# A change to a kernel

A Trainium2 kernel in raw Bass. Each change is traced through the code before it is run; then its result is given, and at the end why.

## The inputs

From the reference program:

~~~python
kernel_name = 'mk_seq_preln_d1_jaxref_r8_d3a063'
~~~

The reference program's inputs, by name, type and shape:

~~~text
L0_attn_hidden_states: float32 [16, 256, 128]
L0_attn_attn_norm_w: float32 [128]
L0_attn_Wq: float32 [128, 64]
L0_attn_Wk: float32 [128, 64]
L0_attn_Wv: float32 [128, 128]
L0_attn_Wg: float32 [128, 128]
L0_attn_Wgk1: float32 [128, 16]
L0_attn_Wgk2: float32 [16, 64]
L0_attn_bgk2: float32 [64]
L0_attn_gnorm_w: float32 [32]
L0_attn_Wo: float32 [128, 128]
L0_attn_mlp_norm_w: float32 [128]
L0_attn_W_gate: float32 [128, 352]
L0_attn_W_up: float32 [128, 352]
L0_attn_W_down: float32 [352, 128]
L0_ffn_ew: float32 [6, 3]
L0_ffn_act_w: float32 [6]
L0_ffn_We: float32 [20, 128, 128]
L0_ffn_be: float32 [20, 128]
L0_ffn_Wq: float32 [6, 128, 128]
L0_ffn_Wk: float32 [6, 128, 128]
L0_ffn_Wv: float32 [6, 128, 128]
L0_ffn_Wo: float32 [6, 128, 128]
L0_ffn_ln_g: float32 [128]
L0_ffn_ln_b: float32 [128]
~~~

## The kernel

This version passes the check below. Parts that the changes do not touch are left out, as marked.

~~~python
from contextlib import ExitStack
import numpy as np
import concourse.bass as bass
from concourse import mybir
ALU = mybir.AluOpType
ACT = mybir.ActivationFunctionType
AX_X = mybir.AxisListType.X
F32 = mybir.dt.float32
F32R = mybir.dt.float32r
BF16 = mybir.dt.bfloat16
U32 = mybir.dt.uint32
P = 128
D = 128
BATCH, T = 16, 256
TILES = BATCH * T // P
LN_EPS, RMS_EPS, FFN_LN_EPS = 1e-5, 1e-6, 1e-6
GH, DK, DV, CHUNK = 4, 16, 32, 64
QK = GH * DK
GATE_NORM = 16.0
RANK = 16
MLP = 352
MT = 3
MROWS = [128, 128, MLP - 256]
TPI = 4
TOK = TPI * P
ITERS = TILES // TPI
BPI = TOK // T
NODES, MAX_PREV, EDGES = 6, 5, 20
H, DH = 8, 16
PAIRS = H // 2
KT = T // P
LIVE = 8
GROUPS = BATCH // LIVE
STEPS = NODES * LIVE * GROUPS
VW = 32
GCOL = 4
JH = H // 2
HALF = P // 2
PARTS = 3
KROWS = PARTS * DH
MROW = 3
MCOLS = 2 * MROW * JH
# ... lines 43 to 48 stand in the diff
RING = ((4, 5), (0, 1), (2, 6))
ORDER = (("x", 0), ("s", 0), ("s", 1), ("x", 1), ("x", 2), ("s", 2), ("x", 3), ("s", 3))
IN, OUT = 3, 7
EARLY = 3
TAILS = {8: ITERS - 2, 12: ITERS - 1}
K_HI, Q_LO, K_LO, Q_HI = range(4)
def graph():
    out, at = [], 0
    for c in range(NODES):
        n = min(c + 1, MAX_PREV)
        s = c - n
        out.append(dict(e=(at + n - 1, at, at + n // 2), src=(c - 1, s, s + n // 2)))
        at += n
    return out
GRAPH = graph()
LOGS = "natural_log_exp_and_others"
def mlp_bank(m, j):
    first = 4 if isinstance(j, int) and j == ITERS - 1 else 6
    return first + (0, 1, 0, 0, 1, 1, 0, 1)[m]
def fold_bank(c):
    return (3, 0, 3, 0, 3, 7)[c]
class Event:
    def __init__(self, sem, place, events):
        self.sem, self.place, self.events = sem, place, events
    def at(self, n):
        return n * self.events + self.place
C_ID, C_CUM, C_MASK, C_MEAN, C_HEAD, C_STATE, C_SIGN, C_END = 0, 128, 256, 768, 896, 900, 1028, 1029
def constants():
    c = np.zeros((P, C_END), np.float32)
# ... lines 78 to 88 left out
def build(nc, a, consts, out):
    ds = bass.ds
    with ExitStack() as ctx:
# ... lines 92 to 107 left out
        xall = sb("xall", [P, TILES, D])
# ... lines 109 to 115 left out
        eps_col = sb("eps_col", [P, 1])
# ... lines 117 to 123 left out
        lng = sb("lng", [P, 2, D])
# ... lines 125 to 131 left out
        mxp = [sb(f"mxp{n}", [P, KT, 2, MROW, JH], BF16) for n in range(2)]
# ... lines 133 to 138 left out
        def carver():
            at = [0]
            def carve(*dims, rows=P):
                n = int(np.prod(dims))
                v = region[0:rows, at[0]:at[0] + n]
                at[0] += n
                assert at[0] <= UW, at[0]
                if len(dims) == 2:
                    v = v.rearrange("p (a b) -> p a b", a=dims[0])
                elif len(dims) == 3:
                    v = v.rearrange("p (a b c) -> p a b c", a=dims[0], b=dims[1])
                return v
            return carve, at
        carve, used = carver()
# ... lines 153 to 170 left out
        sq = carve(TOK)
# ... lines 172 to 183 left out
        rt = carve(2, TPI)
        ss = carve(TPI)
        ve2 = carve(TPI)
        rr2 = carve(TPI)
        rt2 = carve(TPI)
        first_end = used[0]
        carve, used = carver()
        used[0] = later
        wgk1 = carve(RANK)
        wgk1T = carve(P, rows=RANK)
        wgk2 = carve(QK, rows=RANK)
        assert used[0] <= until
        wqkv_raw = xT[:, 0:3 * NODES * D].rearrange("p (j c n) -> p j c n", j=3, c=NODES)
        wo_raw = xT[:, 18 * D:24 * D].rearrange("p (c n) -> p c n", c=NODES)
        weT = xT[:, 24 * D:30 * D].rearrange("p (b n) -> p b n", b=2)
        be_rows = xT[0:EDGES, 30 * D:31 * D]
        used[0] = first_end
        we_raw = carve(EDGES, D)
        wqk = carve(2 * NODES, D).rearrange("p (j c) n -> p j c n", j=2)
        carve, used = carver()
        probT = [carve(KT * H, T) for _ in range(2)]
        rec = carve(KT * H)
        ctxc = carve(T)
        ctxT = carve(T)
        fy = [carve(KT, D) for _ in range(FYS)]
        fyn = carve(KT, D)
        fst = carve(KT, 6)
        fag = carve(KT, 2)
# ... lines 212 to 217 stand in the diff
        mx = [carve(KT * 2 * JH) for _ in range(2)]
        mrest = carve(KT * 2 * JH)
        x1n = carve(TPI, D)
        st2 = carve(TPI, 6)
        mv2 = carve(TPI, 2)
        ve3 = carve(TPI)
        rr3 = carve(TPI)
        rt3 = carve(TPI)
        def names(text):
            return {n: sem(n) for n in text.split()}
        def chain(name, events):
            one, events = sem(name), events.split()
            return {e: Event(one, k + 1, len(events)) for k, e in enumerate(events)}
        L = names("x_first x_half x_in const_in wa_in gk_in wo_in mlp_in cols_in nodew_in wout_in scal_in ln_in")
        S = names("wa_ok we_t we_c fold_ps fold_ok be_c "
                  "bias_w wz_ok am0 pads_ok eps_ok one_ok ones_ok heads_ok scaled_ok prep_d")
        A = names("xn_ok h_ok hT_ps hT_ok z_ps b_ps eb_ok qkp_ps qke_ok qbd_ok "
                  "v_ps v_ok g_ps eg_ok sg_ok keT_ps keT_ok kv_ps am_ok "
                  "n_ok nT_ps nT_ok gate_ps up_ps eg2_ok si_ok hid_ok y_ps res_ok x1_ok xn2_ok "
                  "xT_ps xT_ok t1_ok xa_ok")
        B = names("qk_ps v_ps2 qk_ok hi_ok lo_ok vals_ok s_ps max_ok mhi_ok mrest_ok mmid_ok mlo_ok mt_ps mt_ok x_ps exp_ok pv_ok "
                  "node_ok vones off_ok out_ok out_stored last_stored")
        A.update(chain("ln1", "bn1 mv1 ve_ok rl ra rb rc rstd1_ok"))
        A.update(chain("rms2", "ve2_ok r2l r2a r2b r2c rstd2_ok"))
        A.update(chain("ln2", "bn2 mv2 ve3_ok r3l r3a r3b r3c rstd3_ok"))
        B.update(chain("fsum", "fin_read fbn fag_ok"))
        B.update(chain("fin", "frl fra frb frc frd fr_ok fnb_ok fyn_ok"))
        B.update(chain("fout", "fg_ok"))
        A.update(chain("logsig", "zb_ok za_ok e_ok l_ok gl_ok"))
        A.update(chain("state", "kvs_ok s2m_ok s2_ok s3m_ok s3_ok"))
        A.update(chain("outs", "o_ps o_ok"))
        A.update(chain("heads", "sq_ok ms_ps msl_ok rstd_ok u_ok at_ps x2_ok ss_ok"))
# ... lines 250 to 255 stand in the diff
        x_d = a["L0_attn_hidden_states"].rearrange("b t d -> (b t) d").rearrange("(n p) d -> p n d", p=P)
        out_d = out.rearrange("b t d -> (b t) d").rearrange("(n t p) d -> n p t d", t=KT, p=P)
        def col(v):
            return v.rearrange("(d a) -> d a", a=1)
        def slots(eng, body, prepare={}):
            for n in range(-1, 3):
                body(*(m if m >= 0 else None for m in (n + 1, n, n - 1, n - 2)))
                if n in prepare:
                    prepare[n]()
            with eng.Fori(3, ITERS - 1) as n:
                body(n + 1, n, n - 1, n - 2)
            for n in range(ITERS - 1, ITERS + 2):
                body(*(m if m < ITERS else None for m in (n + 1, n, n - 1, n - 2)))
                if n in prepare:
                    prepare[n]()
        class Step:
            def __init__(self, n):
                self.n = n
                self.c, self.lb = n % (NODES * LIVE) // LIVE, n % LIVE
                self.f = n // (NODES * LIVE) * LIVE + self.lb
                self.last = self.c == NODES - 1
            def nodes(self):
                whole, rest = divmod(self.n, NODES * LIVE)
                return whole * (NODES - 1) * LIVE + min(rest + 1, (NODES - 1) * LIVE)
            def uses(self, ring):
                return self.n // ring + 1
        def late(j):
            if j is None or isinstance(j, int) and (j == 0 or j == ITERS - 1):
                return None
            return j - 1
        def at_slot(t, behind):
            return Step(t - behind) if 0 <= t - behind < STEPS else None
        def node_slots(body):
            for t in range(EARLY, STEPS + W_AT):
# ... lines 290 to 309 left out
        def update(bb, c):
            at = (bb * KT + c // 2) * D
# ... lines 312 to 318 left out
        def final_root(eng, z):
            f = z.f
            eng.wait_ge(B["fra"].sem, B["fra"].at(f))
            eng.tensor_tensor(frt[:, 0, :], fr, fr, ALU.mult)
            eng.tensor_scalar(frt[:, 1, :], fr, 1.5, None, ALU.mult)
            eng.tensor_scalar(fmean, fag[:, :, 0], -1.0, None, ALU.mult)
            eng.tensor_scalar(frt[:, 2, :], fag[:, :, 1], FFN_LN_EPS, -0.5, ALU.add, ALU.mult).then_inc(B["frb"].sem, 1)
            eng.wait_ge(B["frb"].sem, B["frb"].at(f))
            eng.tensor_tensor(frt[:, 0, :], frt[:, 0, :], frt[:, 2, :], ALU.mult).then_inc(B["frc"].sem, 1)
            eng.wait_ge(B["frc"].sem, B["frc"].at(f))
            eng.tensor_tensor(frt[:, 0, :], frt[:, 0, :], fr, ALU.mult).then_inc(B["frd"].sem, 1)
            eng.wait_ge(B["frd"].sem, B["frd"].at(f))
            eng.tensor_tensor(fr, frt[:, 0, :], frt[:, 1, :], ALU.add).then_inc(B["fr_ok"].sem, 1)
            eng.wait_ge(B["fr_ok"].sem, B["fr_ok"].at(f))
            eng.tensor_tensor(fmean, fmean, fr, ALU.mult).then_inc(B["fnb_ok"].sem, 1)
        def final_scale(eng, w):
            f = w.f
            tiles = xall[:, ds(f * KT, KT), :]
            eng.wait_ge(B["fyn_ok"].sem, B["fyn_ok"].at(f))
            eng.tensor_tensor(fyn, fyn, lng[:, 0:1, :].to_broadcast([P, KT, D]), ALU.mult).then_inc(B["fg_ok"].sem, 1)
            eng.wait_ge(B["fg_ok"].sem, B["fg_ok"].at(f))
            eng.tensor_tensor(tiles, fyn, tiles, ALU.add).then_inc(B["out_ok"], 1)
        def by_sync(n):
            ends = [at_slot(n + M_AT, k) for k in (W_AT, V_AT)]
            return any(e is not None and e.last for e in ends)
# ... lines 344 to 358 left out
        def _(sp):
            sp.dma_start(xall[:, 0:TPI, :], x_d[:, 0:TPI, :]).then_inc(L["x_first"], 16)
            sp.dma_start(cst[:, :], consts).then_inc(L["const_in"], 16)
            sp.dma_start(wa[:, 0:QK], a["L0_attn_Wq"]).then_inc(L["wa_in"], 16)
            sp.dma_start(wa[:, QK:2 * QK], a["L0_attn_Wk"]).then_inc(L["wa_in"], 16)
            sp.dma_start(wa[:, 2 * QK:2 * QK + D], a["L0_attn_Wv"]).then_inc(L["wa_in"], 16)
            sp.dma_start(wa[:, 2 * QK + D:], a["L0_attn_Wg"]).then_inc(L["wa_in"], 16)
            sp.dma_start(wo[:, :], a["L0_attn_Wo"]).then_inc(L["wo_in"], 16)
            sp.dma_start(wgu[:, 0, :], a["L0_attn_W_gate"]).then_inc(L["mlp_in"], 16)
            sp.dma_start(wgu[:, 1, :], a["L0_attn_W_up"]).then_inc(L["mlp_in"], 16)
            sp.dma_start(wd[:, 0:2, :], a["L0_attn_W_down"][0:256, :].rearrange("(m p) d -> p m d", p=P)).then_inc(L["mlp_in"], 16)
            sp.dma_start(wd[0:MROWS[2], 2, :], a["L0_attn_W_down"][256:MLP, :]).then_inc(L["mlp_in"], 16)
            sp.dma_start(xall[:, TPI:TILES // 2, :], x_d[:, TPI:TILES // 2, :]).then_inc(L["x_half"], 16)
            sp.dma_start(be_rows, a["L0_ffn_be"]).then_inc(L["nodew_in"], 16)
            sp.dma_start(we_raw, a["L0_ffn_We"].rearrange("e d n -> d e n")).then_inc(L["nodew_in"], 16)
            for j, w in enumerate(("Wq", "Wk", "Wv")):
                sp.dma_start(wqkv_raw[:, j, :, :], a["L0_ffn_" + w].rearrange("c d n -> d c n")).then_inc(L["nodew_in"], 16)
            sp.dma_start(wo_raw, a["L0_ffn_Wo"].rearrange("c d n -> d c n")).then_inc(L["nodew_in"], 16)
            sp.dma_start(xall[:, TILES // 2:, :], x_d[:, TILES // 2:, :]).then_inc(L["x_in"], 16)
            for h in range(H):
                at = VW * (h % GCOL) + DH * (h // GCOL)
                sp.dma_start(w_out[at:at + DH, :, :], a["L0_ffn_Wo"][:, DH * h:DH * h + DH, :].rearrange("c d n -> d c n")).then_inc(L["wout_in"], 16)
            def stack(a):
                r, old = a.n % STACKS, at_slot(a.n, STACKS)
                if old is not None:
                    sp.wait_ge(B["x_ps"], old.n * UNITS + UNITS)
                for blk, (k, q) in enumerate(((K_HI, Q_HI), (K_HI, Q_LO), (K_LO, Q_HI))):
                    if blk == 0:
                        sp.wait_ge(B["hi_ok"], a.n + 1)
                    if blk == 1:
                        sp.wait_ge(B["lo_ok"], a.n + 1)
                    for s in range(2):
                        to = HALF * s + DH * blk
                        sp.dma_start(st[r][to:to + DH, :, :].bitcast(F32),
                                     hl[a.n % 2][HALF * s:HALF * s + HALF, k:q + 1:q - k, :].bitcast(F32))\
                            .then_inc(stacked[r], 16)
            def phase(t, a, s, m, x, d, z, w, v):
                if m is not None and by_sync(m.n):
                    maxima_rows(sp, m)
                if a is not None:
                    stack(a)
# ... lines 400 to 408 stand in the diff
            for n in range(2):
                pool.memset(mst[n][:, :, :], 0.0).then_inc(S["ones_ok"], 1)
            pool.dma_start(scal[:, 0:18], a["L0_ffn_ew"].rearrange("a b -> (a b)").partition_broadcast(P)).then_inc(L["scal_in"], 16)
            pool.dma_start(scal[:, 18:24], a["L0_ffn_act_w"].partition_broadcast(P)).then_inc(L["scal_in"], 16)
            pool.dma_start(lng[:, 0, :], a["L0_ffn_ln_g"].partition_broadcast(P)).then_inc(L["ln_in"], 16)
            pool.dma_start(lng[:, 1, :], a["L0_ffn_ln_b"].partition_broadcast(P)).then_inc(L["ln_in"], 16)
            pool.memset(eps_col[:, :], RMS_EPS).then_inc(S["eps_ok"], 1)
            pool.memset(one_col[:, :], 1.0).then_inc(S["one_ok"], 1)
            pool.memset(qbd, 0.0).then_inc(S["pads_ok"], 1)
            pool.memset(keT, 0.0).then_inc(S["pads_ok"], 1)
            pool.memset(kvs, 0.0).then_inc(S["pads_ok"], 1)
            pool.memset(am, 0.0).then_inc(S["am0"], 1)
            pool.wait_ge(L["const_in"], 16)
            pool.tensor_copy(identb[:, :], ident).then_inc(S["ones_ok"], 1)
            def first(f, i, k, j):
                if k is not None:
                    pool.wait_ge(A["sg_ok"], k + 1)
                    pool.wait_ge(A["o_ok"].sem, A["o_ok"].at(k))
                    pool.tensor_tensor(osb, osb, sg, ALU.mult).then_inc(A["t1_ok"], 1)
                if i is not None:
                    if k is not None:
                        pool.wait_ge(A["x2_ok"].sem, A["x2_ok"].at(k))
                    pool.wait_ge(A["h_ok"], i + 1)
                    pool.tensor_tensor(xn, hh, xs.unsqueeze(2).to_broadcast([P, TPI, D]), ALU.mult).then_inc(A["xn_ok"], 1)
                if f is None and i is None and k is not None:
                    split(stages(0)[1])
                if k is not None:
                    pool.wait_ge(A["rstd2_ok"].sem, A["rstd2_ok"].at(k))
                    pool.tensor_tensor(nn, x2, rr2.unsqueeze(2).to_broadcast([P, TPI, D]), ALU.mult).then_inc(A["n_ok"], 1)
                if k is not None:
                    tiles = xall[:, ds(TPI * k, TPI), :]
                    pool.tensor_tensor(tiles, x2, tiles, ALU.add).then_inc(A["res_ok"], 1)
                if i is not None:
                    for c, (got, scaled, did) in ((1, ("kvs_ok", "s2m_ok", "s2_ok")), (2, ("s2_ok", "s3m_ok", "s3_ok"))):
# ... lines 443 to 447 left out
                        n = pool.tensor_tensor(kvs[:, :, c, :], carried, kvs[:, :, c, :], ALU.add)
# ... lines 449 to 460 left out
            def last_offset(z):
                tiles = xall[:, ds(z.f * KT, KT), :]
                pool.wait_ge(A["xn2_ok"], ITERS)
                pool.tensor_tensor(tiles, tiles, lng[:, 1:2, :].to_broadcast([P, KT, D]), ALU.add).then_inc(B["off_ok"], 1)
            def split_maxima(m):
# ... lines 466 to 469 left out
                flat = mx[m.n % 2].rearrange("p (t s j) -> p t s j", t=KT, s=2)
                rest = mrest.rearrange("p (t s j) -> p t s j", t=KT, s=2)
                hi, mid, low = (mxp[m.n % 2][:, :, :, i, :] for i in range(MROW))
                one = one_col[:, :].unsqueeze(2).unsqueeze(3).to_broadcast([P, KT, 2, JH])
                pool.tensor_tensor(hi, flat, one, ALU.mult).then_inc(B["mhi_ok"], 1)
                pool.wait_ge(B["mhi_ok"], m.n + 1)
                pool.tensor_tensor(rest, flat, hi, ALU.subtract).then_inc(B["mrest_ok"], 1)
                pool.wait_ge(B["mrest_ok"], m.n + 1)
                pool.tensor_tensor(mid, rest, one, ALU.mult).then_inc(B["mmid_ok"], 1)
                pool.wait_ge(B["mmid_ok"], m.n + 1)
                pool.tensor_tensor(low, rest, mid, ALU.subtract).then_inc(B["mlo_ok"], 1)
            def stack_heads():
                pool.wait_ge(L["nodew_in"], 16 * 6)
                for j in range(2):
                    for c in range(NODES):
                        n = pool.tensor_copy(wqk[:, j, c, :].rearrange("p (s d j) -> p s d j", s=2, j=JH),
                                             wqkv_raw[:, j, c, :].rearrange("p (j s d) -> p s d j", j=JH, s=2))
                n.then_inc(S["heads_ok"], 1)
                pool.wait_ge(L["scal_in"], 32)
                pool.wait_ge(L["wout_in"], 16 * H)
                for c in range(NODES):
                    pool.tensor_tensor(w_res[:, c, :], we_raw[:, GRAPH[c]["e"][0], :], scal[:, 3 * c:3 * c + 1].to_broadcast([P, D]), ALU.mult)
                    n = pool.tensor_tensor(w_out[:, c, :], w_out[:, c, :], scal[:, 18 + c:19 + c].to_broadcast([P, D]), ALU.mult)
                n.then_inc(S["scaled_ok"], 1)
            def value_ones():
                pool.wait_ge(S["fold_ok"], NODES)
                pool.wait_ge(S["bias_ps"].sem, S["bias_ps"].at(0))
                for n in range(VALS):
                    v = vaug[n].rearrange("p k (h w) -> p k h w", w=VW)
                    pool.memset(v[:, :, :, DH + 1:], 0.0)
                    pool.memset(v[:, :, :, DH:DH + 1], 1.0).then_inc(B["vones"], 1)
            pool.wait_ge(S["one_ok"], 1)
            slots(pool, first, {0: stack_heads, ITERS - 1: value_ones})
            def phase(t, a, s, m, x, d, z, w, v):
                if m is not None:
# ... lines 505 to 527 stand in the diff
            act.dma_start(wgk2, a["L0_attn_Wgk2"]).then_inc(L["gk_in"], 16)
            act.dma_start(cols[:, 0:1], col(a["L0_attn_attn_norm_w"])).then_inc(L["cols_in"], 16)
            act.dma_start(bgk[:, :], a["L0_attn_bgk2"].partition_broadcast(P)).then_inc(L["gk_in"], 16)
            act.dma_start(cols[:, 1:2], col(a["L0_attn_mlp_norm_w"])).then_inc(L["cols_in"], 16)
            for h in range(GH):
                act.dma_start(cols[DV * h:DV * h + DV, 2:3], col(a["L0_attn_gnorm_w"])).then_inc(L["cols_in"], 16)
            act.preload_act_table_set(LOGS)
            act.wait_ge(S["gk1_t"].sem, S["gk1_t"].at(0))
            act.activation(wgk1T, bank[6][0:RANK, 0:P], ACT.Copy).then_inc(S["gk1_c"].sem, 1)
            def first(f, i, k, j):
                if i is not None:
                    act.wait_ge(S["pads_ok"], 3)
                    act.wait_ge(A["qke_ok"], i + 1)
                    for h in range(GH):
                        n = act.activation(qbd[QK:2 * QK, h, :], qe, ACT.Copy, scale=head_mask[:, h:h + 1])
                    n.then_inc(A["qbd_ok"], 1)
                draining = f is None and i is None
                if draining:
                    gate_tanh(j, 0)
                    if k is not None:
                        phase(*stages(0))
                    gate_tanh(j, 1)
                    if k is None:
                        phase(*stages(2))
                if k is not None:
                    act.wait_ge(A["x2_ok"].sem, A["x2_ok"].at(k))
                    for t in range(TPI):
                        n = act.activation(nn[:, t, :], x2[:, t, :], ACT.Square, accum_out=ss[:, t:t + 1])
                    n.then_inc(A["ss_ok"].sem, 1)
# ... lines 557 to 574 left out
                if i is not None:
                    act.wait_ge(A["g_ps"], i + 1)
                    act.activation(sg, bank[0][:, :], ACT.Tanh, scale=0.5).then_inc(A["eg_ok"], 1)
# ... lines 578 to 594 left out
                if f is not None:
                    act.wait_ge(A["za_ok"].sem, A["za_ok"].at(f))
                    act.activation(za, za, ACT.Exp).then_inc(A["e_ok"].sem, 1)
                    act.wait_ge(A["e_ok"].sem, A["e_ok"].at(f))
                    act.activation(za, za, ACT.Ln, bias=1.0).then_inc(A["l_ok"].sem, 1)
                if i is not None:
                    act.wait_ge(A["o_ps"].sem, A["o_ps"].at(i))
                    act.activation(sq, bank[0][:, :], ACT.Square).then_inc(A["sq_ok"].sem, 1)
# ... lines 603 to 605 left out
                if i is not None:
# ... lines 607 to 613 left out
                    act.activation(sq, bank[5][:, :], ACT.Ln, bias=eps_col[:, 0:1]).then_inc(A["msl_ok"].sem, 1)
                    act.wait_ge(A["msl_ok"].sem, A["msl_ok"].at(i))
                    act.activation(sq, sq, ACT.Exp, scale=-0.5).then_inc(A["rstd_ok"].sem, 1)
                if f is not None:
                    act.wait_ge(A["b_ps"], f + 1)
                    act.activation(eb, bank[1][:, :], ACT.Exp, scale=sign_col).then_inc(A["eb_ok"], 1)
                    act.wait_ge(A["v_ps"], f + 1)
                    act.activation(vsb, quads(4), ACT.Copy).then_inc(A["v_ok"], 1)
            def inverse_root(v, r, n, ready, log, done, sems=A, scale=1.0, bias=0.0):
                act.wait_ge(sems[ready].sem, sems[ready].at(n))
                act.activation(r, v, ACT.Ln, scale=scale, bias=bias).then_inc(sems[log].sem, 1)
                act.wait_ge(sems[log].sem, sems[log].at(n))
                act.activation(r, r, ACT.Exp, scale=-0.5).then_inc(sems[done].sem, 1)
            def copy_qk(a):
# ... lines 628 to 631 left out
                act.activation(qk[a.n % 2][:, 0, :], bank[IN][:, 0:T], ACT.Identity, bias=bcol[:, a.c, 1:2])
                act.activation(qk[a.n % 2][:, 1, :], bank[IN][:, T:2 * T], ACT.Identity, bias=bcol[:, a.c, 0:1]).then_inc(B["qk_ok"], 1)
# ... lines 634 to 636 left out
            def gate_tanh(j, m):
# ... lines 638 to 640 left out
                act.activation(eg[0:MROWS[m], m % 2, :], bank[mlp_bank(m, j)][0:MROWS[m], :], ACT.Tanh, scale=0.5).then_inc(A["eg2_ok"], 1)
            def transposed_weights(c):
                act.wait_ge(S["we_t"], c + 1)
                if c >= 2:
                    act.wait_ge(S["fold_ps"], c - 1)
                act.activation(weT[:, c % 2, :], bank[6 + c % 2][:, 0:3 * D], ACT.Copy).then_inc(S["we_c"], 1)
            def later_weights():
                for c in range(2, NODES):
                    transposed_weights(c)
            def exps(x, k):
                g, kt = unit(k)
                for e in range(2):
                    u = x.n * UNITS + 2 * k + e
                    act.wait_ge(B["x_ps"], u + 1)
                    if x.n > 1 and k == 0 and e == 0:
                        act.wait_ge(B["pv_ok"], x.n - 1)
                    to = probT[x.n % 2][:, kt * H:kt * H + H, :].rearrange("p (j s) q -> p j s q", s=2)[:, 2 * g:2 * g + 2, e, :]
                    act.activation(to, x_bank(x, k, e)[:, :].rearrange("p (j q) -> p j q", j=2), ACT.Exp).then_inc(B["exp_ok"], 1)
            def copy_node(z):
                act.wait_ge(B["node_ps"].sem, B["node_ps"].at(z.n))
                act.activation(node[:, z.lb, z.c, :], bank[OUT][:, T:2 * T], ACT.Identity, bias=bcol[:, z.c, 2:3])\
                    .then_inc(B["node_ok"], 1)
            def copy_vals(m):
                act.wait_ge(B["v_ps2"], m.n + 1)
                if m.n < VALS:
                    act.wait_ge(B["vones"], m.n + 1)
                v = vaug[m.n % VALS].rearrange("p k (h w) -> p k h w", w=VW)
                act.activation(v[:, :, :, 0:DH], bank[IN][:, 0:T].rearrange("p (k h d) -> p k h d", k=KT, h=H), ACT.Copy).then_inc(B["vals_ok"], 1)
            def copy_rows(m):
                act.wait_ge(B["mt_ps"], m.n + 1)
                old = at_slot(m.n, 2)
# ... lines 672 to 677 stand in the diff
                    act.wait_ge(B["out_ok"], z.f)
                for t in range(KT):
                    n = act.activation(fyn[:, t, :], fy[z.f % FYS][:, t, :], ACT.Identity, scale=fr[:, t:t + 1], bias=fmean[:, t:t + 1])
                n.then_inc(B["fyn_ok"].sem, 1)
# ... lines 682 to 691 stand in the diff
                    copy_rows(m)
                if x is not None:
                    exps(x, 1)
                if t - 3 in TAILS:
                    inverse_root(ve3, rr3, TAILS[t - 3], "ve3_ok", "r3l", "r3a")
                if x is not None:
                    exps(x, 2)
                if a is not None:
                    copy_qk(a)
                if x is not None:
                    exps(x, 3)
                if d is not None and not d.last:
# ... lines 704 to 710 stand in the diff
            node_slots(phase)
        @block.vector
        def _(dve):
            def scale_q(c):
                return scal[:, 3 * c:3 * c + 1]
            def first(f, i, k, j):
                if k is not None:
                    dve.wait_ge(A["t1_ok"], k + 1)
                    dve.wait_ge(A["rstd_ok"].sem, A["rstd_ok"].at(k))
                    dve.tensor_tensor(uu, osb, sq, ALU.mult).then_inc(A["u_ok"].sem, 1)
                if i is not None:
                    dve.wait_ge(A["eb_ok"], i + 1)
                    dve.wait_ge(A["qkp_ps"], i + 1)
                    dve.tensor_tensor(qke, bank[2][:, :], eb, ALU.mult).then_inc(A["qke_ok"], 1)
                e = late(j)
                if f is not None:
                    if i is None:
                        dve.wait_ge(L["x_first"], 16)
                    elif isinstance(f, int) and f < ITERS // 2:
                        dve.wait_ge(L["x_half"], 16)
                    else:
                        dve.wait_ge(L["x_in"], 16)
                    for t in range(TPI):
                        n = dve.bn_stats(bst[:, t, :], xall[:, ds(TPI * f + t, 1), :])
                    n.then_inc(A["bn1"].sem, 1)
                if f is not None:
                    dve.wait_ge(A["bn1"].sem, A["bn1"].at(f))
                if k is not None:
# ... lines 739 to 742 left out
                    dve.tensor_tensor(x2, quads(5), xn, ALU.add).then_inc(A["x2_ok"].sem, 1)
# ... lines 744 to 749 left out
                if f is not None:
                    moments(bst, mv, f, "mv1")
                    dve.wait_ge(A["mv1"].sem, A["mv1"].at(f))
                    dve.tensor_scalar(ve[:, 0, :], mv[:, :, 1], LN_EPS, None, ALU.add)
                    dve.tensor_scalar(ve[:, 1, :], mv[:, :, 1], 1.0 + RMS_EPS, RMS_EPS * LN_EPS, ALU.mult, ALU.add).then_inc(A["ve_ok"].sem, 1)
# ... lines 755 to 767 left out
                if k is not None:
                    dve.wait_ge(A["ss_ok"].sem, A["ss_ok"].at(k))
                    dve.tensor_scalar(ve2, ss, 1.0 / D, RMS_EPS, ALU.mult, ALU.add).then_inc(A["ve2_ok"].sem, 1)
# ... lines 771 to 777 left out
                if f is not None:
# ... lines 779 to 785 left out
                    for t in range(TPI):
                        n = dve.tensor_scalar(hh[:, t, :], xall[:, ds(TPI * f + t, 1), :].squeeze(1), mv[:, t, 0:1], rr[:, 1, t:t + 1],
# ... lines 788 to 813 left out
                if i is not None:
                    dve.wait_ge(A["eg_ok"], i + 1)
                    dve.scalar_tensor_tensor(sg, sg, 1.0, bank[0][:, :], ALU.add, ALU.mult).then_inc(A["sg_ok"], 1)
# ... lines 817 to 825 left out
                if f is not None:
                    dve.wait_ge(A["z_ps"], f + 1)
                    zps = bank[1][:, 0:TPI * QK].rearrange("p (t k) -> p t k", t=TPI)
                    dve.tensor_tensor(zb, zps, bgk[:, :].unsqueeze(1).to_broadcast([P, TPI, QK]), ALU.add).then_inc(A["zb_ok"].sem, 1)
# ... lines 830 to 838 left out
            def moments(stats, mv, n, done):
                for t in range(TPI):
                    k = dve.bn_aggr(mv[:, t, :], stats[:, t, :])
                k.then_inc(A[done].sem, 1)
            def newton(eng, v, r, t, n, first, second, third, done, A=A):
# ... lines 844 to 848 left out
                eng.scalar_tensor_tensor(r, t, 1.5, r, ALU.add, ALU.mult).then_inc(A[done].sem, 1)
            def add_mlp(j):
                dve.wait_ge(A["y_ps"], j + 1)
                dve.wait_ge(A["res_ok"], j + 1)
                tiles = xall[:, ds(TPI * j, TPI), :]
                dve.tensor_tensor(tiles, quads(mlp_bank(6, j)), tiles, ALU.add).then_inc(A["x1_ok"], 1)
            def x1_stats(j, tiles=range(TPI)):
                dve.wait_ge(L["x_in"], 16)
                dve.wait_ge(A["x1_ok"], j + 1)
                for t in tiles:
                    n = dve.bn_stats(st2[:, t, :], xall[:, ds(TPI * j + t, 1), :])
                if t == TPI - 1:
                    n.then_inc(A["bn2"].sem, 1)
            def x1_moments(j):
                moments(st2, mv2, j, "mv2")
                dve.wait_ge(A["mv2"].sem, A["mv2"].at(j))
                dve.tensor_scalar(ve3, mv2[:, :, 1], LN_EPS, None, ALU.add).then_inc(A["ve3_ok"].sem, 1)
# ... lines 866 to 869 left out
            def x1_rows(j, tiles):
                for t in tiles:
                    n = dve.tensor_scalar(x1n[:, t, :], xall[:, ds(TPI * j + t, 1), :].squeeze(1), mv2[:, t, 0:1], rr3[:, t:t + 1],
# ... lines 873 to 875 left out
            def silu_gate(j, m):
                n = MROWS[m]
                dve.wait_ge(A["eg2_ok"], j * MT + m + 1)
                dve.scalar_tensor_tensor(eg[0:n, m % 2, :], eg[0:n, m % 2, :], 1.0, bank[mlp_bank(m, j)][0:n, :], ALU.add, ALU.mult)\
# ... lines 880 to 914 left out
            def biases():
# ... lines 916 to 928 left out
                dve.tensor_tensor(bcol[:, :, 2:3], bcol[:, :, 2:3], bprod[:, :, 3:4], ALU.add).then_inc(S["bias_f"].sem, 1)
# ... lines 930 to 945 left out
                blocks = outT.rearrange("p (g b w) -> p g b w", g=2, w=VW)
                dve.wait_ge(B["pv_ok"], d.n + 1)
                dve.transpose(outT, bank[OUT][:, :]).then_inc(B["outT_ok"].sem, 1)
                dve.wait_ge(B["outT_ok"].sem, B["outT_ok"].at(d.n))
                dve.reciprocal(rec.rearrange("p (g b) -> p g b", g=2), blocks[:, :, :, DH]).then_inc(B["rec_ok"].sem, 1)
                dve.wait_ge(B["rec_ok"].sem, B["rec_ok"].at(d.n))
                dve.tensor_tensor(ctxc.rearrange("p (b g d) -> p g b d", g=2, d=DH), blocks[:, :, :, 0:DH],
                                  rec.rearrange("p (g b) -> p g b", g=2).unsqueeze(3).to_broadcast([P, 2, T // VW, DH]), ALU.mult)\
                    .then_inc(B["ctxc_ok"].sem, 1)
            def transpose_back(d):
                if d.n > 0:
                    dve.wait_ge(B["node_ps"].sem, B["node_ps"].at(d.n - 1))
                dve.wait_ge(B["ctxc_ok"].sem, B["ctxc_ok"].at(d.n))
                dve.transpose(ctxT, ctxc).then_inc(B["ctxT_ok"].sem, 1)
            def final_sum(z):
                dve.wait_ge(B["node_ps"].sem, B["node_ps"].at(z.n))
                if z.f >= FYS:
                    dve.wait_ge(B["fyn_ok"].sem, B["fyn_ok"].at(z.f - FYS))
                dve.tensor_tensor(fy[z.f % FYS], bank[OUT][:, T:2 * T].rearrange("p (t d) -> p t d", t=KT),
                                  nb5[:, :].unsqueeze(1).to_broadcast([P, KT, D]), ALU.add).then_inc(B["fin_read"].sem, 1)
            def final_stats(z):
                dve.wait_ge(B["fin_read"].sem, B["fin_read"].at(z.f))
                for t in range(KT):
                    k = dve.bn_stats(fst[:, t, :], fy[z.f % FYS][:, t, :])
                k.then_inc(B["fbn"].sem, 1)
                dve.wait_ge(B["fbn"].sem, B["fbn"].at(z.f))
                if z.f > 0:
                    dve.wait_ge(B["fnb_ok"].sem, B["fnb_ok"].at(z.f - 1))
# ... lines 974 to 989 stand in the diff
                    normalise(d)
                if s is not None:
# ... lines 992 to 1002 stand in the diff
                    x1_stats(TAILS[t - 1], (2, 3))
                if t - 2 in TAILS:
                    dve.wait_ge(A["bn2"].sem, A["bn2"].at(TAILS[t - 2]))
                    x1_moments(TAILS[t - 2])
                if t - 3 in TAILS:
                    x1_norm(TAILS[t - 3], (0, 1))
                if t - 4 in TAILS:
                    x1_rows(TAILS[t - 4], (2, 3))
            slots(dve, first, {0: scale_weights, 2: last_bias})
            node_slots(phase)
        @block.tensor
        def _(pe):
            def mm(o, w, x, start=True, stop=True, skip=False):
                return pe.matmul(o, w, x, start=start, stop=stop, skip_group_check=skip)
            def warm(n, to=7):
                pe.wait_ge(S["ones_ok"], 1)
                for _ in range(n):
                    mm(quads(to), ones[:, :], ones[:, :].unsqueeze(1).to_broadcast([P, 4, P]))
            warm(16)
            pe.wait_ge(L["const_in"], 16)
            pe.wait_ge(L["gk_in"], 48)
            pe.transpose(bank[6][0:RANK, 0:P], wgk1, ident).then_inc(S["gk1_t"].sem, 1)
            pe.wait_ge(S["gk1_c"].sem, S["gk1_c"].at(0))
            mm(bank[6][:, 128:128 + QK], wgk1T, wgk2).then_inc(S["gk_ps"].sem, 1)
            warm(8)
            def first(f, i, k, j):
                if j is not None:
                    pe.wait_ge(A["nT_ok"], j + 1)
# ... lines 1031 to 1087 left out
                if j is not None:
                    last = f is None and i is None and k is None
                    if last:
# ... lines 1091 to 1095 left out
                    if last:
# ... lines 1097 to 1111 left out
                if j is not None:
                    if last:
                        scores(stages(2)[2], 2)
                    mlp_out(j)
                    if last:
# ... lines 1117 to 1130 left out
                if i is not None:
# ... lines 1132 to 1138 left out
                    for t in range(TPI):
                        for cc in range(2):
                            c = 2 * (t % KT) + cc
                            if c > 0:
                                at = t * P + cc * CHUNK
                                n = mm(bank[0][:, at:at + CHUNK], kvs[:, t // KT, c - 1, :], qke[:, at:at + CHUNK],
# ... lines 1145 to 1163 left out
                if i is not None:
# ... lines 1165 to 1167 left out
                    mm(bank[5][:, :], mean_dv, sq).then_inc(A["ms_ps"].sem, 1)
# ... lines 1169 to 1211 left out
            def project_v(m, a):
# ... lines 1213 to 1217 left out
                for kt in range(KT):
# ... lines 1219 to 1269 left out
            def scores(s, k):
# ... lines 1271 to 1280 left out
                for n in range(2):
                    for e in range(2):
                        rows, j = slice(HALF * e, HALF * e + KROWS), 2 * g + n
                        i = mm(s_bank(s, k, e)[:, n * T:n * T + T], st[r][rows, j, T + qt * P:T + qt * P + P], st[r][rows, j, 0:T])
                        if n == 1:
                            i.then_inc(B["s_ps"], 1)
            def weights(x, k):
# ... lines 1288 to 1291 left out
                for e in range(2):
                    rows = slice(HALF * e, HALF * e + HALF)
                    banks_free(x.n + X_AT, "x", k, e)
                    mm(x_bank(x, k, e)[:, :].rearrange("p (j q) -> p j q", j=2), ones[rows, :], mst[x.n % 2][rows, 2 * g:2 * g + 2, :], stop=False, skip=True)
                for n in range(2):
                    for e in range(2):
                        rows, j = slice(HALF * e, HALF * e + KROWS), 2 * g + n
                        i = mm(x_bank(x, k, e)[:, n * T:n * T + T], st[r][rows, j, kt * P:kt * P + P], st[r][rows, j, T:2 * T],
# ... lines 1300 to 1302 left out
            def transpose_maxima(m):
# ... lines 1304 to 1309 left out
                for qt in range(KT):
                    k = pe.transpose(to[:, qt * P:qt * P + P], mxp[m.n % 2][:, qt, :, :, :].rearrange("p s a j -> p (s a j)"), identb[:, :])
                k.then_inc(B["mt_ps"], 1)
            def pv(d):
                pe.wait_ge(B["exp_ok"], d.n * UNITS + UNITS)
                pe.wait_ge(B["vals_ok"], d.n + 1)
                if d.n > 0:
                    old = Step(d.n - 1)
                    if old.last:
                        pe.wait_ge(B["fin_read"].sem, B["fin_read"].at(old.f))
                    else:
                        pe.wait_ge(B["node_ok"], old.nodes())
                for g in range(2):
                    for kt in range(KT):
                        for j in range(GCOL):
                            h = g * GCOL + j
                            k = mm(bank[OUT][32 * j:32 * j + 32, g * T:(g + 1) * T], vaug[d.n % VALS][:, kt, VW * h:VW * h + VW],
                                   probT[d.n % 2][:, kt * H + h, :], start=(kt == 0), stop=(kt == KT - 1), skip=True)
                k.then_inc(B["pv_ok"], 1)
            def residual(d):
                to, prev = bank[OUT], source(d, GRAPH[d.c]["src"][0])
                pe.wait_ge(B["outT_ok"].sem, B["outT_ok"].at(d.n))
                if not d.last:
                    mm(to[:, T:2 * T], w_res[:, d.c, :], prev, stop=False)
                else:
                    for t in range(KT):
                        mm(to[:, T + t * P:T + (t + 1) * P], prev[:, t * P:(t + 1) * P], w_res[:, d.c, :], start=(t == 0), stop=False, skip=True)
            def project(d):
                to = bank[OUT]
                pe.wait_ge(B["ctxT_ok"].sem, B["ctxT_ok"].at(d.n))
                if not d.last:
                    mm(to[:, T:2 * T], w_out[:, d.c, :], ctxT, start=False).then_inc(B["node_ps"].sem, 1)
                else:
                    for t in range(KT):
# ... lines 1344 to 1384 left out
def kernel(**inputs):
# ... lines 1386 to 1395 left out
    out = nc.dram_tensor("out_0", (BATCH, T, D), F32, kind="ExternalOutput").ap()
# ... lines 1397 to 1399 left out
~~~

## The check

Each version is built for the chip and then run in the instruction-level simulator with its race detector on. The run must end, and the outputs must be finite and agree with the reference within bounds. A version can fail by a data race, a semaphore race, a deadlock, NaN or inf, wrong values, a read of memory that it has not written, or a refusal by the build. The simulator fills memory that was never written with NaN and refuses most reads of bytes that still belong to an earlier tile.

## Change 1, to the kernel above

~~~diff
--- before.py
+++ after.py
@@ -43,6 +43,7 @@
 UNITS = 8
 S_AT, M_AT, X_AT, D_AT, Z_AT, W_AT, V_AT = 2, 3, 4, 5, 6, 7, 8
 FYS = 3
+LATE = BATCH - 2
 STACKS = 5
 VALS = 3
 FIRST_RING = (0, 1, 2)
@@ -212,6 +213,11 @@
         fmean = carve(KT)
         fr = carve(KT)
         frt = carve(3, KT)
+        lag = [carve(KT, 2) for _ in range(LATE, BATCH)]
+        lroot = [carve(KT) for _ in range(LATE, BATCH)]
+        lmean = [carve(KT) for _ in range(LATE, BATCH)]
+        lhalf = [carve(KT) for _ in range(LATE, BATCH)]
+        lrt = [carve(KT) for _ in range(LATE, BATCH)]
         node = carve(LIVE, NODES - 1, T)
         used[0] = max(used[0], first_end)
         vaug = [carve(KT, H * VW) for _ in range(VALS)]
@@ -250,6 +256,8 @@
         S.update(chain("gk", "gk1_t gk1_c gk_ps"))
         S.update(chain("bias", "bias_ps bias_c bo_ps bo_ok bias_f nb_b nb_ps"))
         B.update(chain("ctx", "outT_ok rec_ok ctxc_ok ctxT_ok node_ps"))
+        E = [names(f"half{f} log{f} exp{f} sq{f} cube{f} root{f} mean{f} rows{f} gain{f} done{f}") for f in range(LATE, BATCH)]
+        E = [{n.rstrip("0123456789"): e for n, e in one.items()} for one in E]
         a_ps = [sem(f"a_ps{t}") for t in range(TPI)]
         stacked = [sem(f"stacked{r}") for r in range(STACKS)]
         m_in = [[sem(f"m_in{n}{q}") for n in range(2)] for q in ("_pool", "_sync")]
@@ -400,9 +408,11 @@
             for t in range(EARLY):
                 phase(*stages(t))
             node_slots(phase)
-            sp.wait_ge(B["out_ok"], BATCH)
-            sp.dma_start(out_d[BATCH - 1], xall[:, (BATCH - 1) * KT:BATCH * KT, :]).then_inc(B["last_stored"], 16)
-            sp.wait_ge(B["last_stored"], 16)
+            for f in range(LATE, BATCH):
+                for t in range(KT):
+                    sp.wait_ge(E[f - LATE]["done"], t + 1)
+                    sp.dma_start(out_d[f][:, t:t + 1, :], xall[:, f * KT + t:f * KT + t + 1, :]).then_inc(B["last_stored"], 16)
+            sp.wait_ge(B["last_stored"], 16 * KT * (BATCH - LATE))
         @block.gpsimd
         def _(pool):
             pool.memset(ones[:, :], 1.0).then_inc(S["ones_ok"], 1)
@@ -505,23 +515,23 @@
                     split_maxima(m)
                 if m is not None and not by_sync(m.n):
                     maxima_rows(pool, m)
-                if w is not None and w.last and w.n < STEPS - 1:
+                if w is not None and w.last and w.f < LATE:
                     final_root(pool, w)
-                if v is not None and v.last and v.n < STEPS - 1:
+                if v is not None and v.last and v.f < LATE:
                     pool.wait_ge(B["off_ok"], v.f + 1)
                     final_scale(pool, v)
                 if z is not None and z.c == 3:
                     last_offset(z)
                 if a is not None:
                     split(a)
-                if v is not None and v.last and v.n < STEPS - 1:
+                if v is not None and v.last and v.f < LATE:
                     pool.wait_ge(B["out_ok"], v.f + 1)
                     pool.dma_start(out_d[v.f], xall[:, v.f * KT:v.f * KT + KT, :]).then_inc(B["out_stored"], 16)
             pool.wait_ge(L["ln_in"], 32)
             for t in range(1, EARLY):
                 phase(*stages(t))
             node_slots(phase)
-            pool.wait_ge(B["out_stored"], 16 * (BATCH - 1))
+            pool.wait_ge(B["out_stored"], 16 * LATE)
         @block.scalar
         def _(act):
             act.dma_start(wgk1, a["L0_attn_Wgk1"]).then_inc(L["gk_in"], 16)
@@ -672,6 +682,11 @@
                 if old is not None:
                     act.wait_ge(*rows_in(old))
                 act.activation(mrows[m.n % 2][:, :], bank[IN][0:MCOLS, 0:P].bitcast(BF16), ACT.Copy).then_inc(B["mt_ok"], 1)
+            def late_root(k):
+                act.wait_ge(B["fag_ok"].sem, B["fag_ok"].at(LATE + k))
+                act.activation(lroot[k], lag[k][:, :, 1], ACT.Ln, bias=eps_col[:, 0:1]).then_inc(E[k]["log"], 1)
+                act.wait_ge(E[k]["log"], 1)
+                act.activation(lroot[k], lroot[k], ACT.Exp, scale=-0.5).then_inc(E[k]["exp"], 1)
             def final_rows(z):
                 act.wait_ge(B["fnb_ok"].sem, B["fnb_ok"].at(z.f))
                 if z.f > 0:
@@ -682,10 +697,12 @@
             def phase(t, a, s, m, x, d, z, w, v):
                 if x is not None:
                     exps(x, 0)
-                if w is not None and w.last:
+                if w is not None and w.last and w.f < LATE:
                     if w.f > 0:
                         act.wait_ge(B["fyn_ok"].sem, B["fyn_ok"].at(w.f - 1))
                     inverse_root(fag[:, :, 1], fr, w.f, "fag_ok", "frl", "fra", B, bias=eps_col[:, 0:1])
+                if z is not None and z.last and z.f >= LATE:
+                    late_root(z.f - LATE)
                 if t - 6 in TAILS:
                     copy_xT(TAILS[t - 6], IN)
                 if m is not None:
@@ -704,7 +721,7 @@
                     copy_node(d)
                 if m is not None:
                     copy_vals(m)
-                if w is not None and w.last:
+                if w is not None and w.last and w.f < LATE:
                     final_rows(w)
             slots(act, first, {0: later_weights})
             act.preload_act_table_set(LOGS)
@@ -974,16 +991,53 @@
                 for t in range(KT):
                     k = dve.bn_aggr(fag[:, t, :], fst[:, t, :])
                 k.then_inc(B["fag_ok"].sem, 1)
+            def late_stats(k):
+                y = fy[(LATE + k) % FYS]
+                dve.wait_ge(B["fin_read"].sem, B["fin_read"].at(LATE + k))
+                for t in range(KT):
+                    n = dve.bn_stats(fst[:, t, :], y[:, t, :])
+                n.then_inc(B["fbn"].sem, 1)
+                dve.wait_ge(B["fbn"].sem, B["fbn"].at(LATE + k))
+                for t in range(KT):
+                    n = dve.bn_aggr(lag[k][:, t, :], fst[:, t, :])
+                n.then_inc(B["fag_ok"].sem, 1)
+                dve.wait_ge(B["fag_ok"].sem, B["fag_ok"].at(LATE + k))
+                dve.tensor_scalar(lhalf[k], lag[k][:, :, 1], FFN_LN_EPS, -0.5, ALU.add, ALU.mult)
+                dve.tensor_scalar(lmean[k], lag[k][:, :, 0], -1.0, None, ALU.mult).then_inc(E[k]["half"], 1)
+            def late_rows(k):
+                y = fy[(LATE + k) % FYS]
+                dve.wait_ge(E[k]["exp"], 1)
+                dve.tensor_tensor(lrt[k], lroot[k], lroot[k], ALU.mult).then_inc(E[k]["sq"], 1)
+                dve.wait_ge(E[k]["half"], 1)
+                dve.wait_ge(E[k]["sq"], 1)
+                dve.tensor_tensor(lrt[k], lrt[k], lhalf[k], ALU.mult).then_inc(E[k]["cube"], 1)
+                dve.wait_ge(E[k]["cube"], 1)
+                dve.scalar_tensor_tensor(lroot[k], lrt[k], 1.5, lroot[k], ALU.add, ALU.mult).then_inc(E[k]["root"], 1)
+                dve.wait_ge(E[k]["root"], 1)
+                dve.tensor_tensor(lmean[k], lmean[k], lroot[k], ALU.mult).then_inc(E[k]["mean"], 1)
+                dve.wait_ge(E[k]["mean"], 1)
+                for t in range(KT):
+                    dve.tensor_scalar(y[:, t, :], y[:, t, :], lroot[k][:, t:t + 1], lmean[k][:, t:t + 1], ALU.mult, ALU.add)\
+                        .then_inc(E[k]["rows"], 1)
+            def late_scale(k):
+                f = LATE + k
+                y = fy[f % FYS]
+                dve.wait_ge(L["ln_in"], 32)
+                dve.wait_ge(B["off_ok"], BATCH)
+                for t in range(KT):
+                    dve.wait_ge(E[k]["rows"], t + 1)
+                    dve.tensor_tensor(y[:, t, :], y[:, t, :], lng[:, 0, :], ALU.mult).then_inc(E[k]["gain"], 1)
+                for t in range(KT):
+                    at = f * KT + t
+                    dve.wait_ge(E[k]["gain"], t + 1)
+                    dve.tensor_tensor(xall[:, at, :], y[:, t, :], xall[:, at, :], ALU.add).then_inc(E[k]["done"], 1)
             def phase(t, a, s, m, x, d, z, w, v):
                 if z is not None and z.last:
                     final_sum(z)
+                if z is not None and z.last and z.f >= LATE:
+                    late_stats(z.f - LATE)
                 if s is not None:
                     maxes(s, 0)
-                if w is not None and w.n == STEPS - 1:
-                    final_root(dve, w)
-                    dve.wait_ge(L["ln_in"], 32)
-                    dve.wait_ge(B["off_ok"], BATCH)
-                    final_scale(dve, w)
                 if s is not None:
                     maxes(s, 1)
                 if d is not None:
@@ -992,11 +1046,17 @@
                     maxes(s, 2, (0,))
                 if d is not None:
                     transpose_back(d)
-                if z is not None and z.last:
+                if z is not None and z.last and z.f < LATE:
                     final_stats(z)
                 if s is not None:
                     maxes(s, 2, (1,))
                     maxes(s, 3)
+                if z is not None and z.last and z.f >= LATE:
+                    if z.f > LATE:
+                        late_scale(z.f - 1 - LATE)
+                    late_rows(z.f - LATE)
+                    if z.n == STEPS - 1:
+                        late_scale(z.f - LATE)
                 if t in TAILS:
                     x1_stats(TAILS[t], (0, 1))
                 if t - 1 in TAILS:
~~~

### Trace

1. Hunks in order.
 - `LATE = 14`.
 - Ten small carves before `node`: `lag`, `lroot`, `lmean`, `lhalf`, `lrt`, two each.
 - `E`: twenty semaphores, ten per late batch.
 - SP tail: four stores, each behind `done`; `last_stored` to 64.
 - Pool: `final_root`, `final_scale` and the store only for f < 14; `out_stored` to 16 * 14.
 - ACT: `late_root`; `inverse_root` and `final_rows` only for f < 14.
 - DVE: `late_stats`, `late_rows`, `late_scale`; the block for step 95 is removed.

2. Which slots run the new code? STEPS = 96, and last nodes with f = 8..15 are n = 88..95. With Z_AT = 6, z.f = 14 falls at t = 100 and z.f = 15 at t = 101. `range(EARLY, STEPS + W_AT)` ends at t = 102. For f = 13 (n = 93), z is at 99, w at 100 and v at 101. Every late and ordinary call falls inside the loop, and the conditions split f into 0..13 and 14..15 with nothing missing or handled twice.

3. Space. `lag` adds 2*4 floats, and the other four names 2*2 each, so 8 + 16 = 24 floats, or 96 bytes per partition. The value of UW and `first_end` are in left-out lines, so the total cannot be formed. `node` moves up 96 bytes, still 4-byte aligned. `vaug` may move too; it may overlay `we_raw` and `wqk`, but `value_ones` waits `fold_ok` at NODES and `bias_ps` before touching it. The late buffers are first written at t = 100, far behind the first phase.

4. Semaphores. The names `half14`, `log14` and so on lose their digits through `rstrip`, giving `half`, `log`, `exp`, `sq`, `cube`, `root`, `mean`, `rows`, `gain`, `done`, all of which the code uses. The printed declarations come to about 113 before the change and 133 after, against 256 in the Trainium skill's overview. The left-out lines may hold a few more.

5. Chain `fsum` (3 events). `late_stats(0)` waits `fin_read.at(14)` = 43, raises `fbn` to 44 and `fag_ok` to 45. f = 15 runs 46, 47, 48. The order is unbroken, since `final_stats(13)` at t = 99 left 42. Is `fst` rewritten while an old `bn_aggr` reads it? The wait for 43 requires the earlier `fag_ok` count of 42, and the wait for 46 requires 45. Both aggregates have completed.

6. The removed wait on `fnb_ok` in the late path protected `fag`. `late_stats` writes `lag[k]`, so Pool's `final_root(13)`, reading `fag` at t = 100, has no writer beside it.

7. `fy` slots: 14 % 3 = 2 and 15 % 3 = 0. The previous users are f = 11 and f = 12. `final_sum` waits `fyn_ok.at(11)` and `fyn_ok.at(12)`, both raised by `final_rows` for f < 14. `final_rows(13)` reads slot 1 at t = 100, so no late write touches it.

8. Chain `fin` (8 events) now stops at f = 13. Does anything still wait for f = 14? `final_sum(15)` asks only for f = 12; the ACT wait asks for w.f - 1 at most 12; `final_stats` for 13 asks for 12. `out_ok` ends at 14, and the highest waits are Pool's `v.f + 1` = 14 and ACT's 13. The old SP wait at BATCH is gone. Pool stores fourteen tiles, 224 = 16 * LATE.

9. ACT/DVE cycle at t = 100? DVE does `final_sum(14)`, `late_stats(0)`, `normalise(95)`, `transpose_back(95)`, then waits `exp`. ACT has no x (n = 96), does `inverse_root` for 13 on `fag_ok` 42, then `late_root(0)` on 45, which DVE raised before its own wait. PE's `pv(95)` needs `fin_read.at(14)`, raised at the head of DVE's slot, so `normalise` can proceed. ACT's later `final_rows(13)` needs Pool's `fnb_ok`, which follows `fra`, and `out_ok` 13, which Pool makes at t = 100 from f = 12. None of these depends on a later DVE step.

10. At t = 101, DVE raises `fag_ok` 48 before `late_scale(0)` and `late_rows(1)`. ACT's w is n = 94 and skipped; `late_root(1)` then waits 48. `late_scale(1)` follows because `z.n == STEPS - 1`. Pool's v is f = 13 and needs `fyn_ok.at(13)`, made in ACT's previous slot.

11. Same-engine dependences. The Trainium skill's Vector page warns that a DVE read of the preceding op's output needs a semaphore. `lrt` squares after `exp`; the multiply waits `half` and `sq`; the next waits `cube`; the mean product waits `root`; the rows wait `mean`. `lhalf` carries no increment, but the next DVE op raises `half`. Is that enough? The Trainium skill says VectorE's queue is strict FIFO, so the later op's completion stands behind it. ACT reads its Ln result after `log`.

12. Rows and scale for t = 0, 1: `rows` 1 then 2, `gain` 1 then 2, `done` 1 then 2, each wait being t + 1 with one DVE writer. The in-place ops use identical input and output ranges, so the partial-overlap trouble of 2-port modes does not arise.

13. Arithmetic. ACT gives r = (v + 1e-6)^-0.5, as RMS_EPS equals FFN_LN_EPS. DVE forms r*r*(-0.5(v + eps)), then (that + 1.5)*r, the same Newton step as `final_root`. `lmean` becomes -mean*r; the row is y*r - mean*r, then the gain, then the addition to xall. This matches the old formula.

14. Offset and operands. `last_offset` runs sixteen times, the last for n = 79 at t = 85; DVE waits `off_ok` at 16 before reading xall, and `ln_in` at 32 before `lng`. xall tiles 28..31 are [P, D] slices matching `y[:, t, :]`. Pointer scalars are [P, 1], all operands are in SBUF and start at partition 0. The ACT functions Ln and Exp are both in the preloaded set.

15. Stores. SP waits `done` t + 1 before each [P, 1, D] copy. Four DMAs share `last_stored`, and the only wait is for all 64, so partial completions cannot satisfy it early. Pool no longer touches tiles 28..31 at v.

16. No fault was found. The riskiest new access is DVE's in-place use of `fy[0]` and `fy[2]` beside ACT's delayed `final_rows`; `dve.wait_ge(B["fyn_ok"].sem, B["fyn_ok"].at(z.f - FYS))` closes it. The remaining doubt is the unprinted limit UW for 96 more bytes. The forecast is that the version passes.

Verdict before the run: it passes the check (chance of passing: 88 in 100).

### Result

The version passed the check.

## Why change 1 passed

A near version deadlocked:

~~~text
DeadlockException: Deadlock detected!
simulate(): machine quiescent with 13 timeline(s) still parked — deadlock:
  The program has branches, so an instruction said to be still to come may never run.
  Core 0: DVE is stuck at I-9832 (BNStats, kernel.py:998): fsum (Sem190) is 44 and must be >= 46. Everything found on this core that adds to it has run; DVE I-9830 (TensorTensor, kernel.py:981) is the last in program order.
  Core 0: PE is stuck at I-19730 (EventSemaphore, just after kernel.py:1076): barrier_Pool_Activation_PE_DVE_SP_release (Sem97) is 0 and must be >= 1. PL I-19737 (EventSemaphore) would add 4, but comes 1 instruction after I-19736, where PL is stuck.
~~~

From that version to this one:

~~~diff
--- before.py
+++ after.py
@@ -257,5 +257,5 @@
         S.update(chain("bias", "bias_ps bias_c bo_ps bo_ok bias_f nb_b nb_ps"))
         B.update(chain("ctx", "outT_ok rec_ok ctxc_ok ctxT_ok node_ps"))
-        E = [names(f"bn{f} ag{f} half{f} log{f} exp{f} sq{f} cube{f} root{f} mean{f} rows{f} gain{f} done{f}") for f in range(LATE, BATCH)]
+        E = [names(f"half{f} log{f} exp{f} sq{f} cube{f} root{f} mean{f} rows{f} gain{f} done{f}") for f in range(LATE, BATCH)]
         E = [{n.rstrip("0123456789"): e for n, e in one.items()} for one in E]
         a_ps = [sem(f"a_ps{t}") for t in range(TPI)]
@@ -684,5 +684,5 @@
                 act.activation(mrows[m.n % 2][:, :], bank[IN][0:MCOLS, 0:P].bitcast(BF16), ACT.Copy).then_inc(B["mt_ok"], 1)
             def late_root(k):
-                act.wait_ge(E[k]["ag"], 1)
+                act.wait_ge(B["fag_ok"].sem, B["fag_ok"].at(LATE + k))
                 act.activation(lroot[k], lag[k][:, :, 1], ACT.Ln, bias=eps_col[:, 0:1]).then_inc(E[k]["log"], 1)
                 act.wait_ge(E[k]["log"], 1)
@@ -997,10 +997,10 @@
                 for t in range(KT):
                     n = dve.bn_stats(fst[:, t, :], y[:, t, :])
-                n.then_inc(E[k]["bn"], 1)
-                dve.wait_ge(E[k]["bn"], 1)
+                n.then_inc(B["fbn"].sem, 1)
+                dve.wait_ge(B["fbn"].sem, B["fbn"].at(LATE + k))
                 for t in range(KT):
                     n = dve.bn_aggr(lag[k][:, t, :], fst[:, t, :])
-                n.then_inc(E[k]["ag"], 1)
-                dve.wait_ge(E[k]["ag"], 1)
+                n.then_inc(B["fag_ok"].sem, 1)
+                dve.wait_ge(B["fag_ok"].sem, B["fag_ok"].at(LATE + k))
                 dve.tensor_scalar(lhalf[k], lag[k][:, :, 1], FFN_LN_EPS, -0.5, ALU.add, ALU.mult)
                 dve.tensor_scalar(lmean[k], lag[k][:, :, 0], -1.0, None, ALU.mult).then_inc(E[k]["half"], 1)
~~~

The riskiest point is the shared chain `fsum`, with events `fin_read fbn fag_ok`. `Event.at(n)` is `n * events + place`, so every batch must add exactly three. This rule comes from the code.

After f = 13 the count is 42. `final_sum` for f = 14 makes 43. In `late_stats`, `n.then_inc(B["fbn"].sem, 1)` makes 44 and `n.then_inc(B["fag_ok"].sem, 1)` makes 45. f = 15 adds 46, 47 and 48, so `fin_read.at(15)` = 46 can be met.

The near version put those two increments on private `E[k]["bn"]` and `E[k]["ag"]`. Only `final_sum` then added to `fsum`: 43, then 44. The message shows this at the BNStats of the second `late_stats`: "fsum (Sem190) is 44 and must be >= 46", and the last adder in program order was the TensorTensor of `final_sum`. The other parked timelines are likely downstream; beside DVE the message prints only PE's barrier, whose release stands behind a stuck PL instruction.

`late_root` waits `fag_ok.at(LATE + k)`, 45 and then 48. In the kernel before the change, `final_stats` ran for every last node and supplied both increments.

The trace in hindsight. The forecast was right. Step 5 decided it, with the counts 42 to 48 recounted correctly.

Step 8 has one false phrase, "Pool stores fourteen tiles": it issues fourteen stores of `KT` = 2 tiles, 28 tiles in all. Its sum 224 = 16 * LATE stands.

Step 11 infers completion order for `lhalf` from a strict FIFO queue, which the page gives as queue order only. The simulator accepted it; that settles nothing for the chip.

Step 3 rested on the unprinted UW, and step 4 on possible unprinted semaphores; the built and passing version settles both doubts. The remaining counts, including 113 and 133 semaphores and the slots t = 99 to 102, recount correctly.

To carry over. When a change gives some iterations their own path beside a semaphore whose targets are computed as iteration times events, and something still waits for a later target on it, check that the new path still makes every increment of the old one, in the same order. Private semaphores in their place leave the next iteration's target out of reach if it still waits on the shared one.
